# A change to a kernel

A Trainium2 kernel in raw Bass. Each change is traced through the code before it is run; then its result is given, and at the end why.

## The inputs

The reference program's inputs, by name, type and shape:

~~~text
x: float32 [16, 128, 128]
ctx_768: float32 [16, 77, 96]
mask_BxS_bk0: bool [16, 128]
g_xattn: float32 [2]
g_ffn: float32 [2]
L0_xattn_wq: float32 [128, 128]
L0_xattn_bq: float32 [128]
L0_xattn_wk: float32 [96, 128]
L0_xattn_bk: float32 [128]
L0_xattn_wv: float32 [96, 128]
L0_xattn_bv: float32 [128]
L0_xattn_wo: float32 [128, 128]
L0_xattn_bo: float32 [128]
L0_ffn_w1: float32 [8, 512, 128]
L0_ffn_w2: float32 [8, 128, 256]
L0_ffn_router_w: float32 [8, 128]
L1_xattn_Wq: float32 [128, 128]
L1_xattn_Wkv: float32 [256, 96]
L1_ffn_W_r: float32 [128, 128]
L1_ffn_W_k: float32 [128, 128]
L1_ffn_W_v: float32 [128, 128]
L1_ffn_mu_r: float32 [128]
L1_ffn_mu_k: float32 [128]
~~~

## The kernel

This version passes the check below. Parts that the changes do not touch are left out, as marked.

~~~python
from contextlib import ExitStack
import concourse.bass as bass
from concourse import mybir
F32 = mybir.dt.float32
F32R = mybir.dt.float32r
U8 = mybir.dt.uint8
ALU = mybir.AluOpType
ACT = mybir.ActivationFunctionType
AX = mybir.AxisListType
P = 128
KM = 64
KR = 16
LN_EPS = 1e-5
def flamingo_kernel(nc, x, ctx_768, mask_BxS_bk0, g_xattn, g_ffn, wq0, bq0, wk0, bk0, wv0, bv0, wo0, bo0,
                    w1, w2, router_w, wq1, wkv1, w_r, w_k, w_v, mu_r, mu_k, out):
    B, S, D = x.shape
    _, S2, DC = ctx_768.shape
    E, I2, _ = w1.shape
    I = I2 // 2
    H = 16
    DH = D // H
    SCALE = float(DH) ** -0.5
    NR = S2 - KM
# ... lines 24 to 29 stand in the diff
    with ExitStack() as ctx:
        def sb(name, shape, dt=F32, stack=ctx):
# ... lines 32 to 41 stand in the diff
        veps = sb("veps", [P, B])
        rstd_valid = sb("rstd_valid", [P, B])
        neg_half = sb("neg_half", [P, B])
        bns = sb("bns", [P, B, 2, 3])
        st = sb("st", [P, 3, B])
        ident = sb("ident", [P, P])
        tg = sb("tg", [P, 4])
# ... lines 49 to 54 stand in the diff
        bq_col = sb("bq_col", [P, 1])
        wo_tg = sb("wo_tg", [P, D])
        bias_bc = sb("bias_bc", [P, D])
        wq1T = sb("wq1T", [P, D])
        valid = sb("valid", [P, B])
# ... lines 60 to 74 left out
        def finish_stats(dve, stats_step):
            even, odd = bns[:, :, 0, :], bns[:, :, 1, :]
            dve.tensor_tensor(st[:, 0, :], even[:, :, 1], odd[:, :, 1], ALU.subtract).then_inc(stats_step, 1)
            dve.tensor_tensor(st[:, 1, :], even[:, :, 1], odd[:, :, 1], ALU.add).then_inc(stats_step, 1)
            dve.tensor_tensor(st[:, 2, :], even[:, :, 2], odd[:, :, 2], ALU.add).then_inc(stats_step, 1)
            dve.wait_ge(stats_step, 3)
            dve.tensor_scalar(mv[:, :, 0], st[:, 1, :], 0.5, None, ALU.mult).then_inc(stats_step, 1)
            dve.scalar_tensor_tensor(st[:, 0, :], st[:, 0, :], 0.25, st[:, 0, :], ALU.mult, ALU.mult
                                     ).then_inc(stats_step, 1)
            dve.wait_ge(stats_step, 5)
            dve.scalar_tensor_tensor(mv[:, :, 1], st[:, 2, :], 1.0 / D, st[:, 0, :], ALU.mult, ALU.add
                                     ).then_inc(stats_step, 1)
        def finish_rstd(pool, stats_step, eps_added):
            pool.wait_ge(stats_step, 6)
            pool.tensor_scalar(veps[:], mv[:, :, 1], LN_EPS, 1.0, ALU.add, ALU.mult).then_inc(eps_added, 1)
            pool.wait_ge(eps_added, 1)
# ... lines 91 to 106 stand in the diff
        sm = sb("sm", [P, 2, H])
        rc = sb("rc", [P, 2, H])
        rx = sb("rx", [P, 2, P])
        with ExitStack() as su:
            yrep = sb("yrep", [DC, B, 2, P], stack=su)
            w1_sb = sb("w1_sb", [P, E, 4, P], stack=su)
            wk01 = sb("wk01", [DC, 2, D], stack=su)
            wv01 = sb("wv01", [DC, 2, D], stack=su)
            w2_sb = sb("w2_sb", [P, E, I], stack=su)
            wq1_sb = sb("wq1_sb", [P, D], stack=su)
            wkv_sb = sb("wkv_sb", [P, 2, DC], stack=su)
# ... lines 118 to 122 left out
            bo_row = sb("bo_row", [1, D], stack=su)
            bo_tg = sb("bo_tg", [1, D], stack=su)
            ones_row = sb("ones_row", [1, P], stack=su)
            g_sb = sb("g_sb", [P, 4], stack=su)
            mask_u8 = sb("mask_u8", [B, P], U8, stack=su)
# ... lines 128 to 134 stand in the diff
            w_loaded = [sem(f"w_loaded{i}", su) for i in range(E // 2)]
            zeroed = sem("zeroed", su)
            ident_ready = sem("ident_ready", su)
            masks_step = sem("masks_step", su)
            yT_done = sem("yT_done", su)
# ... lines 140 to 156 left out
            stats = sem("stats", su)
            stats_step = sem("stats_step", su)
            eps_added = sem("eps_added", su)
            bias_done = sem("bias_done", su)
            SMALL = 19
            YG = [range(0, 6), range(6, 12), range(12, B)]
# ... lines 163 to 169 stand in the diff
                        (ffn_sb[:, 0, :], w_r), (ffn_sb[:, 1, :], w_k), (ffn_sb[:, 2, :], w_v),
                        (router_sb[:], router_w), (mask_u8[:], mask_BxS_bk0),
                        (bq_col[:], bq0.rearrange("(d o) -> d o", o=1)),
                        (bk_col[:], bk0.rearrange("(d o) -> d o", o=1)),
                        (bv_col[:], bv0.rearrange("(d o) -> d o", o=1)),
# ... lines 175 to 178 left out
                    ):
                        sp.dma_start(dst, src).then_inc(small_loaded, 16)
                    for q in range(NQ):
                        sp.dma_start(xs[:, 4 * q:4 * q + 4, :], x_dram[:, 4 * q:4 * q + 4, :]).then_inc(x_loaded[q], 16)
                    for pair in range(E // 2):
                        es = slice(2 * pair, 2 * pair + 2)
                        sp.dma_start(w1_sb[:, es], w1[es].rearrange("e (k o) i -> o e k i", o=P)
                                     ).then_inc(w_loaded[pair], 16)
                        sp.dma_start(w2_sb[:, es], w2[es].rearrange("e h i -> h e i")).then_inc(w_loaded[pair], 16)
                @block.gpsimd
                def _(pool):
                    pool.memset(ident[:], 0.0).then_inc(zeroed, 1)
                    pool.memset(head_mask[:], 1.0).then_inc(zeroed, 1)
                    pool.memset(main_mask[:], 1.0).then_inc(zeroed, 1)
# ... lines 193 to 202 left out
                    pool.affine_select(out=ident[:], in_=ident[:], compare_op=ALU.not_equal, fill=1.0, base=0,
                                       pattern=[[-1, P]], channel_multiplier=1).then_inc(ident_ready, 1)
                    n = 0
                    for mask, step, pat in ((head_mask, DH, [[-DH, H]]), (main_mask, P // 2, [[-P // 2, 2], [0, DH]]),
                                            (rest_mask, KR, [[-KR, 8]])):
                        pool.affine_select(out=mask[:], in_=mask[:], compare_op=ALU.is_ge, fill=0.0, base=0,
                                           pattern=pat, channel_multiplier=1).then_inc(masks_step, 1)
                        n += 1
                        pool.wait_ge(masks_step, n)
                        pool.affine_select(out=mask[:], in_=mask[:], compare_op=ALU.is_ge, fill=0.0, base=step - 1,
                                           pattern=[[-s, c] for s, c in pat], channel_multiplier=-1
                                           ).then_inc(masks_step, 1)
# ... lines 215 to 217 left out
                    for base in (0, -E):
                        pool.affine_select(out=sel_f, in_=sel_f, compare_op=ALU.not_equal, fill=1.0, base=base,
                                           pattern=[[-1, E], [0, P]], channel_multiplier=1).then_inc(masks_step, 1)
                        n += 1
                        pool.wait_ge(masks_step, n)
# ... lines 223 to 230 stand in the diff
                    finish_rstd(pool, stats_step, eps_added)
                @block.tensor
                def _(pe):
                    pe.wait_ge(ident_ready, 1)
                    pe.wait_ge(y_loaded, 16)
                    for n, group in enumerate(YG):
                        for i, b in enumerate(group):
                            mm = pe.transpose(pbank(n)[0:DC, i * S2:(i + 1) * S2], y_sb[:, b, :], ident[0:S2, 0:S2])
                        mm.then_inc(yT_done, 1)
                    pe.wait_ge(small_loaded, 16 * SMALL)
                    pe.wait_ge(mask_float, 1)
                    pe.transpose(pbank(3)[:, 0:128], wq1_sb[:], ident[:])
                    for i in range(2):
                        pe.transpose(pbank(3)[0:DC, 128 + 128 * i:256 + 128 * i], wkv_sb[:, i, :], ident[:])
                    pe.transpose(pbank(3)[:, 384:384 + B], mask_f, ident[0:B, 0:B])
                    pe.transpose(pbank(3)[:, 400:400 + E], router_sb[:], ident[0:E, 0:E]).then_inc(small_T, 1)
                    for i in range(3):
                        mm = pe.transpose(pbank(4)[:, 128 * i:128 * i + 128], ffn_sb[:, i, :], ident[:])
                    mm.then_inc(small_T, 1)
# ... lines 250 to 252 left out
                    for layer in range(2):
                        for group in YG:
                            if n >= 3:
                                pe.wait_ge(k_copied, n - 2)
                            w = len(group) * S2
                            pe.matmul(pbank(5 + n % 3)[:, 0:w], wk01[:, layer, :],
# ... lines 259 to 261 left out
                    for b in range(B):
                        if b >= 2:
                            pe.wait_ge(v_copied_dve if b % 2 else v_copied_act, b // 2)
                        for part in range(2):
                            mm = pe.matmul(pbank(b % 2)[:, 256 * part:256 * part + 256], yrep[:, b, part, :],
                                           wv01[:], start=True, stop=True)
                        mm.then_inc(v_done, 1)
# ... lines 269 to 272 left out
                    for pair in range(E // 2):
                        pe.wait_ge(w_loaded[pair], 32)
                        for g in range(3):
# ... lines 276 to 280 left out
                            for i in range(4):
                                src = (w1_sb[:, 2 * pair + g, i, :] if g < 2 else
                                       w2_sb[:, 2 * pair + i // 2, P * (i % 2):P * (i % 2) + P])
                                mm = pe.transpose(pbank(3 + n % 2)[:, P * i:P * i + P], src, ident[:])
                            mm.then_inc(wT_done, 1)
                            n += 1
                @block.scalar
                def _(act):
                    act.wait_ge(small_loaded, 16 * SMALL)
                    act.activation(tg[:], g_sb[:], ACT.Tanh).then_inc(tg_ready, 1)
                    for n, group in enumerate(YG):
                        act.wait_ge(yT_done, n + 1)
                        act.copy(yT[:, group[0]:group[-1] + 1, :],
                                 pbank(n)[0:DC, 0:len(group) * S2]).then_inc(yT_copied, 1)
                    act.wait_ge(small_T, 1)
                    act.copy(wk01[:, 1, :], pbank(3)[0:DC, 128:256]).then_inc(small_copied, 1)
                    act.copy(wv01[:, 1, :], pbank(3)[0:DC, 256:384]).then_inc(small_copied, 1)
                    act.copy(wq1T[:], pbank(3)[:, 0:128]).then_inc(small_copied, 1)
                    act.copy(valid[:], pbank(3)[:, 384:384 + B])
                    act.wait_ge(zeroed, 12)
                    act.copy(routerh[:, 0:E], pbank(3)[:, 400:400 + E]).then_inc(router_high, 1)
                    act.wait_ge(small_T, 2)
                    act.copy(w_rT[:], pbank(4)[:, 0:128])
                    act.copy(w_kT[:], pbank(4)[:, 128:256])
                    act.copy(w_vT[:], pbank(4)[:, 256:384]).then_inc(small_copied, 1)
                    n = 0
                    for layer in range(2):
                        for group in YG:
                            act.wait_ge(k_done, n + 1)
                            act.activation(kT[:, layer, group[0]:group[-1] + 1, :],
                                           pbank(5 + n % 3)[:, 0:len(group) * S2], ACT.Identity,
                                           bias=bk_col[:] if layer == 0 else 0.0).then_inc(k_copied, 1)
                            n += 1
                    for b in range(0, B, 2):
                        act.wait_ge(v_done, b + 1)
                        act.copy(vc[:, b].rearrange("p a l d -> p (a l d)"), pbank(0)).then_inc(v_copied_act, 1)
                    act.wait_ge(bias_done, 1)
                    act.copy(bias_bc[:], pbank(2)[:, 0:D])
                    for n in range(3 * E // 2):
                        pair, g = n // 3, n % 3
                        act.wait_ge(wT_done, n + 1)
                        act.copy(w1h[:, 2 * pair + g, :] if g < 2 else
                                 w2h[:, 2 * pair:2 * pair + 2].rearrange("p e k d -> p (e k d)"),
                                 pbank(3 + n % 2)).then_inc(wT_high, 1)
                @block.vector
# ... lines 326 to 331 stand in the diff
                    dve.tensor_scalar(wo_tg[:], wo_sb[:], tg[:, 0:1], None, ALU.mult).then_inc(scaled, 1)
                    dve.tensor_scalar(bo_tg[:], bo_row[:], tg[0:1, 0:1], None, ALU.mult).then_inc(scaled, 1)
                    dve.tensor_scalar(bv_bc, ones_pp, bv_col[:, 0:1], None, ALU.mult).then_inc(scaled, 1)
                    dve.wait_ge(yT_copied, 3)
                    dve.tensor_copy(yrep[:, :, 0, :].rearrange("c b (r k) -> c b r k", r=2),
                                    yT[:, :, 0:KM].unsqueeze(2).to_broadcast([DC, B, 2, KM])).then_inc(yrep_ready, 1)
                    dve.tensor_copy(yrep[:, :, 1, :].rearrange("c b (r k) -> c b r k", r=8)[:, :, :, 0:NR],
                                    yT[:, :, KM:S2].unsqueeze(2).to_broadcast([DC, B, 8, NR])).then_inc(yrep_ready, 1)
# ... lines 340 to 342 left out
                    for b in range(B):
# ... lines 344 to 349 left out
                        dve.bn_stats(bns[:, b].rearrange("p a s -> p (a s)"), xs[:, b, :]).then_inc(stats, 1)
                    dve.wait_ge(stats, B)
# ... lines 352 to 358 left out
        def attention(layer):
            with ExitStack() as at:
                def s_(name):
                    return sem(f"{name}{layer}", at)
                xn_ready = s_("xn_ready")
                bias_added = s_("bias_added")
                xnT_done = s_("xnT_done")
                xnT_ready = s_("xnT_ready")
                q_done = s_("q_done")
                q_ready = s_("q_ready")
# ... lines 369 to 375 stand in the diff
                part_sum = s_("part_sum")
                sum_ready = s_("sum_ready")
                recip_ready = s_("recip_ready")
                rx_ready = s_("rx_ready")
                rT_done = s_("rT_done")
                rT_ready = s_("rT_ready")
                pT_done = s_("pT_done")
                pT_ready = s_("pT_ready")
# ... lines 384 to 390 stand in the diff
                stats_step = s_("stats_step")
                eps_added = s_("eps_added")
                tile_xs = xs[:].rearrange("p (g u) d -> p g u d", u=2)
                tile_mv = mv[:].rearrange("p (g u) s -> p g u s", u=2)
                tile_bns = bns[:].rearrange("p (g u) a s -> p g u (a s)", u=2)
                tile_rstd = rstd[:].rearrange("p (g u) -> p g u", u=2)
# ... lines 397 to 418 stand in the diff
                    with eng.Fori(2, B // 2 - 1) as g:
                        for u in range(2):
                            body(g, u, 2 * g + u)
                    for t in range(B - 2, B + 3):
                        body(t // 2, t % 2, t)
                def stage(t, k):
                    return not isinstance(t, int) or k <= t < B + k
                with nc.Block() as block:
# ... lines 427 to 513 stand in the diff
                                    pe.matmul(out_ps, oT[:, u, :], wo_tg[:], start=True, stop=True
# ... lines 515 to 541 stand in the diff
                                    act.activation(part, part, ACT.Exp, scale=SCALE).then_inc(exp_done, 1)
                                    if n == 1 and stage(t, 2) and layer == 1:
                                        act.wait_ge(pv_done, t - 1)
                                        act.copy(oT[:, u, :], o_ps).then_inc(oT_ready, 1)
                            elif stage(t, 2) and layer == 1:
                                act.wait_ge(pv_done, t - 1)
                                act.copy(oT[:, u, :], o_ps).then_inc(oT_ready, 1)
                        slots(act, body)
                    @block.vector
                    def _(dve):
                        def normalise(g, u, t):
                            factor = tile_rstd if layer == 0 else tile_rstd_valid
                            dve.tensor_scalar(xn[:, u, :], tile_xs[:, g, u, :], tile_mv[:, g, u, 0:1],
                                              factor[:, g, u:u + 1], ALU.subtract, ALU.mult).then_inc(xn_ready, 1)
# ... lines 556 to 609 stand in the diff
                                dve.wait_ge(sum_ready, t)
                                dve.reciprocal(rc[:, v, :], sm[:, v, :]).then_inc(recip_ready, 1)
                                dve.wait_ge(recip_ready, t)
                                if layer == 0 and stage(t, 3):
                                    dve.wait_ge(rT_done, t - 2)
                                dve.tensor_scalar(rx[:, v, :].rearrange("p (h d) -> p h d", h=H),
                                                  rc[:, v, :].unsqueeze(2).to_broadcast([P, H, DH]),
                                                  1.0 if layer == 0 else tg[:, 1:2], None, ALU.mult
                                                  ).then_inc(rx_ready, 1)
                        if layer == 1:
                            dve.tensor_tensor(rstd_valid[:], rstd[:], valid[:], ALU.mult).then_inc(factor_ready, 1)
# ... lines 621 to 623 left out
                        dve.wait_ge(stats, B)
                        finish_stats(dve, stats_step)
        attention(0)
        with ExitStack() as mo:
# ... lines 628 to 632 left out
            sg = pT[:, 0:1024].rearrange("p (u n) -> p u n", u=2)
# ... lines 634 to 650 left out
            xn_ready = sem("m_xn_ready", mo)
# ... lines 652 to 672 left out
            res_done = sem("m_res_done", mo)
            stats = sem("m_stats", mo)
# ... lines 675 to 704 left out
            with nc.Block() as block:
                @block.tensor
                def _(pe):
                    def inner(q, j, n):
                        e, half = j // 2, j % 2
                        if not (isinstance(n, int) and n < 2):
# ... lines 711 to 713 left out
                        for ps, off in ((gate_ps(j), half * P), (up_ps(j), I + half * P)):
                            wh, wl = w1h[:, e, off:off + P], w1l[:, e, off:off + P]
                            pe.matmul(ps, wl, xTh[:, q, :], start=True, stop=False)
                            pe.matmul(ps, wh, xTl[:, q, :], start=False, stop=False)
                            mm = pe.matmul(ps, wh, xTh[:, q, :], start=False, stop=True)
                        mm.then_inc(h_done, 1)
                    def spread(q, j, n):
                        if not (isinstance(n, int) and n < 2):
# ... lines 722 to 726 left out
                    def outer(q, j, n):
                        e, half, u = j // 2, j % 2, j % 4
                        pe.wait_ge(y_low, n + 1)
                        if j == 0 and not (isinstance(q, int) and q == 0):
# ... lines 731 to 743 left out
                    def prepare(g, piece):
                        if piece == 1:
                            pe.wait_ge(xn_ready, 4 * g + 4)
                            if not isinstance(g, int):
                                pe.wait_ge(res_done, g - 1)
                            for i in range(4):
                                mm = pe.transpose(col_ps[:, P * i:P * i + P], xm[:, i, :], ident[:])
                            mm.then_inc(xT_done, 1)
# ... lines 752 to 759 left out
                        if piece == 4:
                            pe.wait_ge(lgT_ready, g + 1)
                            for i in range(4):
                                mm = pe.transpose(col_ps[:, P * i:P * i + P], lgT[:, P * i:P * i + P], ident[:])
                            mm.then_inc(routed, 1)
                        if piece == 9:
                            pe.wait_ge(comb_ready, g + 1)
                            for i in range(4):
                                mm = pe.transpose(row_ps[0:2 * E, P * i:P * i + P], comb2[:, i, :], ident[:])
                            mm.then_inc(combT_done, 1)
                    def finish(q, j):
                        if isinstance(q, int) and j < LAG:
                            outer(q, UNITS - LAG + j, q * UNITS + UNITS - LAG + j)
                        if j == 4:
                            pe.wait_ge(oT_ready, q + 1)
                            pe.wait_ge(route_step, STEPS * q + STEPS)
                            for i in range(4):
                                mm = pe.transpose(col_ps[:, P * i:P * i + P], om[:, P * i:P * i + P], ident[:])
                            mm.then_inc(o_done, 1)
                    program(pe, unit, prepare, finish)
                @block.scalar
                def _(act):
                    def high(j, n):
# ... lines 783 to 785 left out
                        act.copy(yh[:, j % 4, :], yv[:, j % 2, :]).then_inc(y_high, 1)
# ... lines 787 to 791 left out
                    def prepare(g, piece):
                        if piece == 1:
                            act.wait_ge(xT_done, g + 1)
                            act.copy(xTh[:, g, :], col_ps).then_inc(xT_high, 1)
                        if piece == 3:
                            act.wait_ge(lgT_done, g + 1)
                            act.copy(lgT[:], row_ps).then_inc(lgT_ready, 1)
# ... lines 799 to 801 left out
                        if piece == 9:
                            act.wait_ge(combT_done, g + 1)
                            act.copy(combT[0:2 * E, g, :], row_ps[0:2 * E, :]).then_inc(combT_ready, 1)
                    def finish(q, j):
                        if isinstance(q, int) and j == 0:
                            high(UNITS - 1, q * UNITS + UNITS - 1)
                        if j == 2:
                            act.wait_ge(down_done, q * UNITS + UNITS)
                            act.copy(om, mo_ps).then_inc(oT_ready, 1)
# ... lines 811 to 822 left out
                def _(dve):
                    def unit(q, j, n):
                        u = j % 2
                        dve.wait_ge(silu_done, n + 1)
                        dve.tensor_tensor(au[:, u, :], sg[:, u, :], up_ps(j), ALU.mult).then_inc(up_done, 1)
# ... lines 828 to 831 left out
                        dve.tensor_tensor(yv[:, u, :], au[:, u, :], cb_ps, ALU.mult).then_inc(y_done, 1)
                    def prepare(g, piece):
# ... lines 834 to 838 left out
                        if piece == 0:
                            for i in range(4):
                                dve.tensor_scalar(xm[:, i, :], q_xs[:, g, i, :], q_mv[:, g, i, 0:1],
                                                  q_rstd[:, g, i:i + 1], ALU.subtract, ALU.mult).then_inc(xn_ready, 1)
# ... lines 843 to 871 left out
                    def finish(q, j):
                        if j == 5:
                            dve.wait_ge(o_done, q + 1)
                            dve.tensor_tensor(q_xs[:, q], q_xs[:, q], col_ps.rearrange("p (i d) -> p i d", i=4),
                                              ALU.add).then_inc(res_done, 1)
                            dve.wait_ge(res_done, q + 1)
                            dve.wait_ge(silu_done, UNITS)
                            for i in range(4):
                                dve.bn_stats(q_bns[:, q, i, :], q_xs[:, q, i, :]).then_inc(stats, 1)
                    program(dve, unit, prepare, finish)
                    dve.wait_ge(stats, B)
                    finish_stats(dve, stats_step)
        attention(1)
        with ExitStack() as ff:
            xn = sb("xn_f", [P, 2, 4, D], stack=ff)
            xT = sb("xT_f", [P, 2, 4, P + 1], stack=ff)
            pr = sb("prev_r", [P, 2, 512], stack=ff)
# ... lines 889 to 896 left out
            xn_ready = sem("f_xn_ready", ff)
# ... lines 898 to 908 left out
            res_done = sem("f_res_done", ff)
            with nc.Block() as block:
# ... lines 911 to 914 left out
                def _(dve):
                    def mix(n):
# ... lines 917 to 919 left out
                        for i in range(4):
                            b = 4 * n + i
                            dve.tensor_scalar(xn[:, u, i, :], xs[:, b, :], mv[:, b, 0:1], rstd[:, b:b + 1],
                                              ALU.subtract, ALU.mult).then_inc(xn_ready, 1)
# ... lines 924 to 926 left out
                        for dst, col in ((pr, 2), (pk, 3)):
                            dve.tensor_scalar(dst[:, u, :].rearrange("p (i t) -> p i t", i=4), prev,
                                              mus[:, col:col + 1], None, ALU.mult).then_inc(prev_ready, 1)
# ... lines 930 to 962 left out
                def _(pe):
                    def first(n):
# ... lines 965 to 967 left out
                        for i in range(4):
                            pe.wait_ge(xn_ready, 4 * n + i + 1)
                            mm = pe.transpose(pbank(u)[:, P * i:P * i + P], xn[:, u, i, :], ident[:])
# ... lines 971 to 978 left out
                    def second(n):
# ... lines 980 to 986 left out
                        for i in range(4):
                            mm = pe.transpose(pbank(u)[:, P * i:P * i + P], ov[:, u, P * i:P * i + P], ident[:])
# ... lines 989 to 995 left out
                def _(act):
                    def gather(n):
                        u = n % 2
                        act.wait_ge(xT_done, n + 1)
                        if n >= 2:
                            act.wait_ge(mix_ready, 2 * (n - 1))
                        act.copy(xT[:, u, :, 1:P + 1], pbank(u).rearrange("p (i t) -> p i t", i=4)
                                 ).then_inc(xT_ready, 1)
# ... lines 1004 to 1024 left out
def kernel(**inputs):
# ... lines 1026 to 1035 left out
    shape = inputs["x"].shape
# ... lines 1037 to 1040 left out
~~~

## The check

Each version is built for the chip and then run in the instruction-level simulator with its race detector on. The run must end, and the outputs must be finite and agree with the reference within bounds. A version can fail by a data race, a semaphore race, a deadlock, NaN or inf, wrong values, a read of memory that it has not written, or a refusal by the build. The simulator fills memory that was never written with NaN and refuses most reads of bytes that still belong to an earlier tile. The race detector takes semaphore waits and drains, with what follows from them, as order. Queue order serves between TensorE's matmuls and transposes, except in the row-tile case below; on another engine it does not order a compute instruction's write after an earlier compute instruction's read, whatever the distance. It also counts as data races, when nothing orders them, two engines on one PSUM bank and 32-partition quadrant, reads included; two matmuls from different row tiles of one tiling mode into one bank and quadrant; and two Pool instructions in which different Q7 cores both read or both write the same 16 partitions, the cores being counted from each operand's start partition. A wait on an engine's compute instruction covers its earlier compute instructions. Most reads of SBUF or PSUM bytes last written under another tensor's name are refused, padding included.

## Change 1, to the kernel above

~~~diff
--- before.py
+++ after.py
@@ -24,6 +24,8 @@
     MAIN, REST = H * KM, H * KR
     COLS = MAIN + REST
     CH = COLS // P
+    RG = P // 32
+    HG = H // RG
     CM = MAIN // P
     NQ = B // 4
     assert S == P and D == P and H * DH == P and 0 < NR <= KR and B % 4 == 0 and E == 8 and I == 2 * P
@@ -32,10 +34,10 @@
             return stack.enter_context(nc.sbuf_tensor(name, shape, dt))
         def sem(name, stack=ctx):
             return stack.enter_context(nc.semaphore(name))
-        bank = [ctx.enter_context(nc.psum_tensor(f"bank{i}", [P, 512], F32)) for i in range(5)]
-        scores_ps = ctx.enter_context(nc.psum_tensor("scores_ps", [P, 3 * 512], F32))
+        bank = [ctx.enter_context(nc.psum_tensor(f"bank{i}", [P, 512], F32)) for i in range(4)]
+        scores_ps = ctx.enter_context(nc.psum_tensor("scores_ps", [P, 4 * 512], F32))
         def pbank(i):
-            return bank[i][:, :] if i < 5 else scores_ps[:, (i - 5) * 512:(i - 4) * 512]
+            return bank[i][:, :] if i < 4 else scores_ps[:, (i - 4) * 512:(i - 3) * 512]
         xs = sb("xs", [P, B, D])
         mv = sb("mv", [P, B, 2])
         rstd = sb("rstd", [P, B])
@@ -49,6 +51,7 @@
         kT = sb("kT", [P, 2, B, S2])
         vc = sb("vc", [P, B, 2, 2, D])
         head_mask = sb("head_mask", [P, H])
+        group_mask = sb("group_mask", [P, HG])
         main_mask = sb("main_mask", [P, 2 * DH])
         rest_mask = sb("rest_mask", [P, 8])
         wq0_sb = sb("wq0_sb", [P, D])
@@ -91,16 +94,14 @@
             pool.tensor_tensor(rstd[:], veps[:], neg_half[:], ALU.pow)
         x_dram = x.rearrange("b t d -> t b d")
         out_dram = out.rearrange("b t d -> t b d")
-        kbd = sb("kbd", [P, 2, COLS])
-        vbd = sb("vbd", [P, 2, COLS + P])
+        kbd = sb("kbd", [P, 2, HG * S2])
+        vbd = sb("vbd", [P, 2, (CM + RG) * 32])
         pr = sb("pr", [P, 2, COLS])
         pT = sb("pT", [P, COLS])
         work = sb("work", [P, 4, 2, D])
         xn, xnT, qT, tmp = (work[:, i] for i in range(4))
         oT = sb("oT", [P, 2, P])
         rT = sb("rT", [P, 2, P])
-        mxm = sb("mxm", [P, 2, H])
-        mxr = sb("mxr", [P, 2, H])
         mx = sb("mx", [P, 2, H])
         smm = sb("smm", [P, 2, H])
         smr = sb("smr", [P, 2, H])
@@ -128,7 +129,7 @@
             yT = pr[0:DC, 0, 0:B * S2].rearrange("p (b k) -> p b k", b=B)
             mask_f = tmp[0:B, 0, :]
             bv_bc, ones_pp = rx[:, 0, :], rx[:, 1, :]
-            y_sb = kbd[0:S2].rearrange("p u c -> p (u c)")[:, 0:B * DC].rearrange("p (b c) -> p b c", b=B)
+            y_sb = sb("y_sb", [S2, B, DC], stack=su)
             sel_f = pT[:, 0:E * P].rearrange("p (e t) -> p e t", e=E)
             y_loaded = sem("y_loaded", su)
             small_loaded = sem("small_loaded", su)
@@ -163,7 +164,7 @@
             with nc.Block() as block:
                 @block.sync
                 def _(sp):
-                    sp.dma_start(y_sb, ctx_768.rearrange("b k c -> k b c")).then_inc(y_loaded, 16)
+                    sp.dma_start(y_sb[:], ctx_768.rearrange("b k c -> k b c")).then_inc(y_loaded, 16)
                     for dst, src in (
                         (wk01[:, 0, :], wk0), (wv01[:, 0, :], wv0), (wq0_sb[:], wq0), (wo_sb[:], wo0),
                         (wq1_sb[:], wq1), (wkv_sb[:], wkv1.rearrange("(l o) c -> o l c", l=2)),
@@ -223,8 +224,6 @@
                     pool.tensor_copy(sel[:], sel_f)
                     pool.memset(combT[:].bitcast(F32), 0.0)
                     pool.memset(vbd[:], 0.0)
-                    pool.wait_ge(yT_done, 3)
-                    pool.memset(kbd[:], 0.0)
                     pool.wait_ge(yrep_ready, 2)
                     pool.wait_ge(k_done, 6)
                     pool.memset(pr[:], 0.0)
@@ -326,6 +325,8 @@
                 def _(dve):
                     dve.wait_ge(small_loaded, 16 * SMALL)
                     dve.tensor_copy(mask_f, mask_u8[:]).then_inc(mask_float, 1)
+                    dve.wait_ge(masks_step, 6)
+                    dve.tensor_reduce(group_mask[:], head_mask[:].rearrange("p (g h) -> p h g", g=RG), AX.X, ALU.add)
                     dve.tensor_scalar(mus[:, 2:4], mus[:, 0:2], -1.0, 1.0, ALU.mult, ALU.add)
                     dve.wait_ge(tg_ready, 1)
                     dve.wait_ge(zeroed, 12)
@@ -369,7 +370,6 @@
                 kbd_ready = s_("kbd_ready")
                 vbd_ready = s_("vbd_ready")
                 scored = s_("scored")
-                part_max = s_("part_max")
                 max_ready = s_("max_ready")
                 shifted = s_("shifted")
                 exp_done = s_("exp_done")
@@ -384,7 +384,7 @@
                 pv_done = s_("pv_done")
                 oT_ready = s_("oT_ready")
                 out_done = s_("out_done")
-                scaled_out = s_("scaled_out")
+                out_read = s_("out_read")
                 factor_ready = s_("factor_ready")
                 res_done = s_("res_done")
                 stats = s_("stats")
@@ -397,22 +397,24 @@
                 tile_rstd_valid = rstd_valid[:].rearrange("p (g u) -> p g u", u=2)
                 tile_kT = kT[:, layer].rearrange("p (g u) k -> p g u k", u=2)
                 tile_vc = vc[:].rearrange("p (g u) a l d -> p g u a l d", u=2)
-                xn_ps = bank[0][:, 0:P]
-                rT_ps = bank[0][:, P:2 * P]
-                q_ps = bank[0][:, 2 * P:3 * P]
-                o_ps = bank[1][:, 0:P]
-                out_ps = bank[1][:, P:2 * P]
-                GROUPS = [(0, 4), (4, 8), (8, CH)]
+                xn_ps, rT_ps = bank[0][:, 0:P], bank[0][:, P:2 * P]
+                o_ps, out_ps, q_ps = (bank[1][:, P * i:P * i + P] for i in range(3))
+                GROUPS = [(bank[2], 0, range(0, CM, 2)), (bank[3], 0, range(1, CM, 2)), (bank[0], 2 * P, range(CM, CH))]
+                def t_after(t, n):
+                    return not isinstance(t, int) or t >= n
+                sc = scores_ps[:].rearrange("p (g c) -> p g c", g=RG)[:, :, 0:HG * S2].rearrange(
+                    "p g (h k) -> p g h k", h=HG)
                 def pr_main(u):
-                    return pr[:, u, 0:MAIN].rearrange("p (h k) -> p h k", h=H)
+                    return pr[:, u, 0:MAIN].rearrange("p (g h k) -> p g h k", g=RG, h=HG)
                 def pr_rest(u):
-                    return pr[:, u, MAIN:COLS].rearrange("p (h k) -> p h k", h=H)[:, :, 0:NR]
+                    return pr[:, u, MAIN:COLS].rearrange("p (g h k) -> p g h k", g=RG, h=HG)[:, :, :, 0:NR]
                 def parts(u):
-                    return pr_main(u)[:, 0:H // 2], pr_main(u)[:, H // 2:H], pr_rest(u)
-                def parts_by_head(m, u):
-                    return m[:, u, 0:H // 2], m[:, u, H // 2:H], m[:, u, :]
-                sc_main = scores_ps[:, 0:MAIN].rearrange("p (h k) -> p h k", h=H)
-                sc_rest = scores_ps[:, MAIN:COLS].rearrange("p (h k) -> p h k", h=H)[:, :, 0:NR]
+                    return pr_rest(u), pr_main(u)[:, 0:RG // 2], pr_main(u)[:, RG // 2:RG]
+                def score_parts():
+                    return sc[:, :, :, KM:S2], sc[:, 0:RG // 2, :, 0:KM], sc[:, RG // 2:RG, :, 0:KM]
+                def max_parts(u):
+                    m = mx[:, u, :].rearrange("p (g h) -> p g h", g=RG)
+                    return m, m[:, 0:RG // 2], m[:, RG // 2:RG]
                 def slots(eng, body):
                     for t in range(4):
                         body(t // 2, t % 2, t)
@@ -427,87 +429,96 @@
                     @block.gpsimd
                     def _(pool):
                         def body(g, u, t):
+                            if stage(t, 3):
+                                xt = tile_xs[:, g - 2 + u, 1 - u, :]
+                                pool.wait_ge(out_read, t - 2)
+                                if layer == 0:
+                                    pool.wait_ge(bias_added, t - 2)
+                                pool.tensor_tensor(xt, xt, tmp[:, 1 - u, :], ALU.add).then_inc(res_done, 1)
                             if stage(t, 0):
                                 if stage(t, 2):
-                                    pool.wait_ge(scored, t - 1)
-                                src = tile_kT[:, g, u, :]
+                                    pool.wait_ge(scored, 2 * (t - 1))
                                 pool.tensor_tensor(
-                                    kbd[:, u, 0:MAIN].rearrange("p (h k) -> p h k", h=H),
-                                    src[:, 0:KM].unsqueeze(1).to_broadcast([P, H, KM]),
-                                    head_mask[:].unsqueeze(2).to_broadcast([P, H, KM]), ALU.mult).then_inc(kbd_ready, 1)
-                                pool.tensor_tensor(
-                                    kbd[:, u, MAIN:COLS].rearrange("p (h k) -> p h k", h=H)[:, :, 0:NR],
-                                    src[:, KM:S2].unsqueeze(1).to_broadcast([P, H, NR]),
-                                    head_mask[:].unsqueeze(2).to_broadcast([P, H, NR]), ALU.mult).then_inc(kbd_ready, 1)
+                                    kbd[:, u, :].rearrange("p (h k) -> p h k", h=HG),
+                                    tile_kT[:, g, u, :].unsqueeze(1).to_broadcast([P, HG, S2]),
+                                    group_mask[:].unsqueeze(2).to_broadcast([P, HG, S2]), ALU.mult).then_inc(kbd_ready, 1)
+                            if stage(t, 0):
+                                if layer == 0:
+                                    pool.wait_ge(xn_ready, t + 1)
+                                    pool.tensor_tensor(tile_xs[:, g, u, :], tile_xs[:, g, u, :], bias_bc[:],
+                                                       ALU.add).then_inc(bias_added, 1)
                                 if stage(t, 2):
                                     pool.wait_ge(pv_done, t - 1)
                                 v = tile_vc[:, g, u, :, layer, :]
                                 pool.tensor_tensor(
-                                    vbd[:, u, 0:CM * (P + 2 * DH)].rearrange("p (c w) -> p c w", c=CM)[:, :, 0:2 * DH],
-                                    v[:, 0, :].rearrange("p (c r) -> p c r", c=CM),
-                                    main_mask[:].unsqueeze(1).to_broadcast([P, CM, 2 * DH]), ALU.mult
+                                    vbd[:, u, 0:CM * 32].rearrange("p (j a w) -> p j a w", j=RG, w=2 * DH)[:, :, 0:4:3, :],
+                                    v[:, 0, :].rearrange("p (j a w) -> p j a w", j=RG, w=2 * DH),
+                                    main_mask[:].unsqueeze(1).unsqueeze(1).to_broadcast([P, RG, 2, 2 * DH]), ALU.mult
                                 ).then_inc(vbd_ready, 1)
                                 pool.tensor_tensor(
-                                    vbd[:, u, MAIN:MAIN + 2 * (P + 8 * DH)].rearrange("p (c w) -> p c w", c=2)[
-                                        :, :, 0:8 * DH].rearrange("p c (h d) -> p c h d", h=8),
+                                    vbd[:, u, CM * 32:(CM + RG) * 32].rearrange("p (c h d) -> p c h d", c=2, h=8),
                                     v[:, 1, :].rearrange("p (c h d) -> p c h d", c=2, h=8),
                                     rest_mask[:].unsqueeze(1).unsqueeze(3).to_broadcast([P, 2, 8, DH]), ALU.mult
                                 ).then_inc(vbd_ready, 1)
-                                if layer == 0:
-                                    pool.wait_ge(xn_ready, t + 1)
-                                    pool.tensor_tensor(tile_xs[:, g, u, :], tile_xs[:, g, u, :], bias_bc[:],
-                                                       ALU.add).then_inc(bias_added, 1)
                         slots(pool, body)
                         finish_rstd(pool, stats_step, eps_added)
                     @block.tensor
                     def _(pe):
+                        def transpose_chunks(u, n):
+                            ps, c0, chunks = GROUPS[n]
+                            for i, c in enumerate(chunks):
+                                mm = pe.transpose(ps[:, c0 + P * i:c0 + P * i + P], pr[:, u, P * c:P * c + P], ident[:])
+                            mm.then_inc(pT_done, 1)
                         def body(g, u, t):
                             if stage(t, 0):
                                 pe.wait_ge(xn_ready, t + 1)
-                                if stage(t, 1):
-                                    pe.wait_ge(q_ready, t)
-                                if stage(t, 3) and layer == 0:
-                                    pe.wait_ge(rT_ready, t - 2)
+                                if stage(t, 3):
+                                    pe.wait_ge(pT_ready, 3 * (t - 2))
+                                    if layer == 0:
+                                        pe.wait_ge(rT_ready, t - 2)
                                 pe.transpose(xn_ps, xn[:, u, :], ident[:]).then_inc(xnT_done, 1)
                             if stage(t, 2):
                                 pe.wait_ge(exp_done, 3 * (t - 1))
                                 if stage(t, 3):
                                     pe.wait_ge(pT_ready, 3 * (t - 2))
-                                for n, (c0, c1) in enumerate(GROUPS):
-                                    for c in range(c0, c1):
-                                        mm = pe.transpose(bank[2 + n][:, P * (c - c0):P * (c - c0) + P],
-                                                          pr[:, u, P * c:P * c + P], ident[:])
-                                    mm.then_inc(pT_done, 1)
+                                transpose_chunks(u, 0)
                             if stage(t, 0):
                                 pe.wait_ge(xnT_ready, t + 1)
-                            if stage(t, 2) and layer == 0:
-                                pe.wait_ge(rx_ready, t - 1)
-                                if not stage(t, 0):
-                                    pe.wait_ge(q_ready, B)
-                                pe.transpose(rT_ps, rx[:, u, :], ident[:]).then_inc(rT_done, 1)
-                            if stage(t, 0):
+                                if stage(t, 3):
+                                    pe.wait_ge(out_read, t - 2)
                                 pe.matmul(q_ps, wq0_sb[:] if layer == 0 else wq1T[:], xnT[:, u, :],
                                           start=True, stop=True).then_inc(q_done, 1)
                             if stage(t, 2):
+                                transpose_chunks(u, 1)
+                                if not stage(t, 0) and layer == 0:
+                                    pe.wait_ge(rT_ready, t - 2)
+                                transpose_chunks(u, 2)
+                                if layer == 0:
+                                    pe.wait_ge(rx_ready, t - 1)
+                                    pe.transpose(rT_ps, rx[:, u, :], ident[:]).then_inc(rT_done, 1)
                                 pe.wait_ge(vbd_ready, 2 * (t - 1))
-                                if stage(t, 3):
+                                if stage(t, 0):
+                                    pe.wait_ge(q_ready, t + 1)
+                                elif stage(t, 3):
                                     pe.wait_ge(out_read, t - 2)
-                                for n, (c0, c1) in enumerate(GROUPS):
+                                for n in range(3):
                                     pe.wait_ge(pT_ready, 3 * (t - 2) + n + 1)
-                                    for c in range(c0, c1):
-                                        mm = pe.matmul(o_ps, vbd[:, u, P * c:P * c + P], pT[:, P * c:P * c + P],
-                                                       start=(c == 0), stop=(c == CH - 1))
+                                    for j in range(RG):
+                                        w = 2 * j + n if n < 2 else CM + j
+                                        c = 4 * n + j if n < 2 else CM + j // 2
+                                        mm = pe.matmul(o_ps[32 * j:32 * j + 32, :], vbd[:, u, 32 * w:32 * w + 32],
+                                                       pT[:, P * c:P * c + P], start=(n == 0), stop=(n == 2))
                                 mm.then_inc(pv_done, 1)
                             if stage(t, 0):
                                 pe.wait_ge(q_ready, t + 1)
-                                pe.wait_ge(kbd_ready, 2 * (t + 1))
-                                if stage(t, 1):
-                                    pe.wait_ge(shifted, 3 * t)
-                                for c0 in range(0, COLS, 512):
-                                    c1 = min(c0 + 512, COLS)
-                                    mm = pe.matmul(scores_ps[:, c0:c1], qT[:, u, :], kbd[:, u, c0:c1],
-                                                   start=True, stop=True)
-                                mm.then_inc(scored, 1)
+                                pe.wait_ge(kbd_ready, t + 1)
+                                for r in range(RG):
+                                    if r % 2 == 0 and stage(t, 1):
+                                        pe.wait_ge(shifted, 3 * (t - 1) + 2 + r // 2)
+                                    mm = pe.matmul(scores_ps[:, 512 * r:512 * r + HG * S2], qT[32 * r:32 * r + 32, u, :],
+                                                   kbd[32 * r:32 * r + 32, u, :], start=True, stop=True)
+                                    if r % 2 == 1:
+                                        mm.then_inc(scored, 1)
                             if stage(t, 2):
                                 pe.wait_ge(oT_ready, t - 1)
                                 if layer == 0:
@@ -515,27 +526,37 @@
                                               ).then_inc(out_done, 1)
                                 else:
                                     pe.transpose(out_ps, oT[:, u, :], ident[:]).then_inc(out_done, 1)
-                        out_read = res_done if layer == 0 else scaled_out
                         slots(pe, body)
                     @block.scalar
                     def _(act):
+                        def gather(t, n):
+                            ps, c0, chunks = GROUPS[n]
+                            act.wait_ge(pT_done, 3 * (t - 2) + n + 1)
+                            act.copy(pT[:, 4 * P * n:4 * P * n + P * len(chunks)], ps[:, c0:c0 + P * len(chunks)]
+                                     ).then_inc(pT_ready, 1)
                         def body(g, u, t):
                             if stage(t, 0):
                                 act.wait_ge(xnT_done, t + 1)
                                 act.copy(xnT[:, u, :], xn_ps).then_inc(xnT_ready, 1)
+                            if stage(t, 3) and layer == 0:
+                                act.wait_ge(out_done, t - 2)
+                                if t_after(t, 5):
+                                    act.wait_ge(res_done, t - 4)
+                                act.copy(tmp[:, 1 - u, :], out_ps).then_inc(out_read, 1)
                             if stage(t, 2):
                                 if stage(t, 3):
                                     act.wait_ge(pv_done, t - 2)
-                                for n, (c0, c1) in enumerate(GROUPS):
-                                    act.wait_ge(pT_done, 3 * (t - 2) + n + 1)
-                                    act.copy(pT[:, P * c0:P * c1], bank[2 + n][:, 0:P * (c1 - c0)]).then_inc(pT_ready, 1)
+                                gather(t, 0)
                             if stage(t, 0):
                                 act.wait_ge(q_done, t + 1)
                                 act.activation(qT[:, u, :], q_ps, ACT.Identity,
                                                bias=bq_col[:] if layer == 0 else 0.0).then_inc(q_ready, 1)
-                            if stage(t, 2) and layer == 0:
-                                act.wait_ge(rT_done, t - 1)
-                                act.copy(rT[:, u, :], rT_ps).then_inc(rT_ready, 1)
+                            if stage(t, 2):
+                                gather(t, 1)
+                                gather(t, 2)
+                                if layer == 0:
+                                    act.wait_ge(rT_done, t - 1)
+                                    act.copy(rT[:, u, :], rT_ps).then_inc(rT_ready, 1)
                             if stage(t, 1):
                                 for n, part in enumerate(parts(1 - u)):
                                     act.wait_ge(shifted, 3 * (t - 1) + n + 1)
@@ -556,54 +577,42 @@
                         def body(g, u, t):
                             v = 1 - u
                             if stage(t, 1):
-                                dve.wait_ge(scored, t)
-                                dve.tensor_reduce(mxm[:, v, :], sc_main, AX.X, ALU.max).then_inc(part_max, 1)
-                                dve.tensor_reduce(mxr[:, v, :], sc_rest, AX.X, ALU.max).then_inc(part_max, 1)
-                            if stage(t, 3):
-                                xt = tile_xs[:, g - 2 + u, v, :]
+                                for half in range(2):
+                                    dve.wait_ge(scored, 2 * (t - 1) + half + 1)
+                                    dve.tensor_reduce(max_parts(v)[1 + half],
+                                                      sc[:, RG // 2 * half:RG // 2 * half + RG // 2], AX.X, ALU.max
+                                                      ).then_inc(max_ready, 1)
+                            if stage(t, 3) and layer == 1:
                                 dve.wait_ge(out_done, t - 2)
-                                if layer == 0:
-                                    dve.wait_ge(bias_added, t - 2)
-                                    dve.tensor_tensor(xt, xt, out_ps, ALU.add).then_inc(res_done, 1)
-                                else:
-                                    dve.tensor_tensor(tmp[:, v, :], out_ps, rx[:, v, :], ALU.mult
-                                                      ).then_inc(scaled_out, 1)
+                                if t_after(t, 5):
+                                    dve.wait_ge(res_done, t - 4)
+                                dve.tensor_tensor(tmp[:, v, :], out_ps, rx[:, v, :], ALU.mult).then_inc(out_read, 1)
                             if stage(t, 1):
-                                dve.wait_ge(part_max, 2 * t)
-                                dve.tensor_tensor(mx[:, v, :], mxm[:, v, :], mxr[:, v, :], ALU.max
-                                                  ).then_inc(max_ready, 1)
-                            if stage(t, 3):
-                                if layer == 0:
-                                    dve.wait_ge(res_done, t - 2)
-                                    dve.wait_ge(pT_ready, 3)
-                                    dve.bn_stats(tile_bns[:, g - 2 + u, v, :], xt).then_inc(stats, 1)
-                                else:
-                                    dve.wait_ge(scaled_out, t - 2)
-                                    dve.tensor_tensor(xt, xt, tmp[:, v, :], ALU.add).then_inc(res_done, 1)
-                            if stage(t, 1):
-                                dve.wait_ge(max_ready, t)
+                                dve.wait_ge(max_ready, 2 * t)
                                 if stage(t, 3):
                                     dve.wait_ge(pT_done, 3 * (t - 2))
-                                for part, ps, m in zip(parts(v), (sc_main[:, 0:H // 2], sc_main[:, H // 2:H], sc_rest),
-                                                       parts_by_head(mx, v)):
-                                    dve.tensor_tensor(part, ps, m.unsqueeze(2).to_broadcast([P, *part.shape[1:]]),
+                                for part, ps, m in zip(parts(v), score_parts(), max_parts(v)):
+                                    dve.tensor_tensor(part, ps, m.unsqueeze(3).to_broadcast(list(part.shape)),
                                                       ALU.subtract).then_inc(shifted, 1)
-                            if stage(t, 3) and layer == 1:
-                                dve.wait_ge(res_done, t - 2)
-                                dve.wait_ge(pT_ready, 3)
-                                dve.bn_stats(tile_bns[:, g - 2 + u, v, :], xt).then_inc(stats, 1)
                             if stage(t, -1) and stage(t, 0):
                                 if stage(t, 1):
                                     dve.wait_ge(xnT_done, t)
                                 normalise(g + u, v, t + 1)
                             if stage(t, 1):
+                                dve.wait_ge(exp_done, 3 * (t - 1) + 1)
+                                dve.tensor_reduce(smr[:, v, :].rearrange("p (g h) -> p g h", g=RG), pr_rest(v), AX.X,
+                                                  ALU.add).then_inc(part_sum, 1)
                                 dve.wait_ge(exp_done, 3 * t)
-                                dve.tensor_reduce(smm[:, v, :], pr_main(v), AX.X, ALU.add).then_inc(part_sum, 1)
-                                dve.tensor_reduce(smr[:, v, :], pr_rest(v), AX.X, ALU.add).then_inc(part_sum, 1)
+                                dve.tensor_reduce(smm[:, v, :].rearrange("p (g h) -> p g h", g=RG), pr_main(v), AX.X,
+                                                  ALU.add).then_inc(part_sum, 1)
                             if stage(t, 2) and layer == 0:
                                 dve.wait_ge(pv_done, t - 1)
                                 dve.wait_ge(rT_ready, t - 1)
                                 dve.tensor_tensor(oT[:, u, :], o_ps, rT[:, u, :], ALU.mult).then_inc(oT_ready, 1)
+                            if stage(t, 3):
+                                dve.wait_ge(res_done, t - 2)
+                                dve.wait_ge(pT_ready, 3)
+                                dve.bn_stats(tile_bns[:, g - 2 + u, v, :], tile_xs[:, g - 2 + u, v, :]).then_inc(stats, 1)
                             if stage(t, 1):
                                 dve.wait_ge(part_sum, 2 * t)
                                 dve.tensor_tensor(sm[:, v, :], smm[:, v, :], smr[:, v, :], ALU.add).then_inc(sum_ready, 1)
~~~

### Trace

1. The diff, hunk by hunk.
 - Constants: RG = 4, HG = 4. With P = 128, H = 16, DH = 8: MAIN = 1024, REST = 256, COLS = 1280, CH = 10, CM = 8.
 - PSUM: `bank` has 4 entries and `scores_ps` has 4 banks; `pbank(4)` is now scores bank 0.
 - SBUF: `group_mask` [P, 4] is new; `kbd` shrinks to [P, 2, 4*S2] and `vbd` to [P, 2, 384]; `mxm` and `mxr` go.
 - Setup: `y_sb` gets its own tensor. Pool loses `wait_ge(yT_done, 3)` and the `kbd` memset. DVE builds `group_mask` after `masks_step` 6.
 - Semaphores: `part_max` and `scaled_out` go; `out_read` is a semaphore.
 - Attention bank map: bank 0 holds xn, rT and chunk group 2 (columns 256 to 511); bank 1 holds o, out and q; banks 2 and 3 hold chunk groups 0 and 1.
 - Pool: residual add from `tmp`, grouped `kbd`, compact `vbd`.
 - PE: row-tiled scores, column-tiled PV, split transposes. ACT: `gather`, copy of out to `tmp`. DVE: half maxima, reordered parts.

2. Bank count and space. 4 + 4 = 8 PSUM banks, as 5 + 3 before; `pbank(5 + n % 3)` maps to scores banks 1 to 3, as distinct as before. In SBUF, `vbd` drops from 11264 to 3072 bytes per partition, and `kbd` from 10240 to at most 2560. The old view of `y_sb` fitted inside `kbd`, so the new one takes at most 10240. No growth in total.

3. Who writes `kbd` before its first read? The Pool product covers `kbd[:, u, :]` entirely, [P, 4, S2], so the dropped memset is not needed. The dropped `yT_done` wait guarded only the bytes of the old `y_sb`, and the memset of `pr` still waits for `yrep_ready` 2 and `k_done` 6, the readers of `yT`. Closed.

4. `group_mask`. `head_mask[p, h]` is 1 where p // 8 == h. The view "p (g h) -> p h g" summed over g gives 1 where (p // 8) % 4 == h. The three masks take two `masks_step` increments each, so 6 means the masks are ready; lines 215 to 217 are left out but the printed sel_f increments come later on Pool. The reader is Pool in a later block.

5. PV values. `vbd[:, u, 0:256]` as (j a w) with j = 4, w = 16 gives a = 4; `0:4:3` picks a = 0 and 3. Window 2j holds heads 4j, 4j+1 in its first 16 columns; window 2j+1 holds heads 4j+2, 4j+3 in its last 16. The others stay zero from the memset. `gather(t, n)` puts chunk 2j + n at pT position 4n + j, and the matmul uses `c = 4 * n + j`. For j = 3, n = 1: window 7, position 7, chunk 7, heads 14 and 15, rows 112 to 127. The rest: window 8 + j, position 8 + j // 2; j = 3 gives columns 352 to 383, heads 12 to 15, in chunk 9. Consistent.

6. Could the `start` flags spoil a partial sum in bank 1? The Trainium skill's PSUM page says a first matmul clears bits of the whole bank on its quadrants. Each j stays in its own quadrant, starts at n = 0, and no q or out matmul is issued between n = 0 and n = 2. Harmless.

7. Row-tiled scores. Rows 32r to 32r+31 of qT and `kbd` go to scores bank r, so different row tiles never share a bank. At t = 1, r = 0 waits `shifted` 2 (rest and first half read), and r = 2 waits 3. The rest read touches all banks and is part 1, so it is covered. DVE reads half 0 after `scored` 1, while PE fills banks 2 and 3. Ordered.

8. Bank 1 in layer 0. q matmul at t = 3 waits `out_read` 1 (ACT's out copy); DVE's o read was covered by `oT_ready` 1 in slot 2, and `q_ready` 3 covers ACT's q read. The PV matmul at t = 3 waits `q_ready` 4. The out matmul waits `oT_ready`, after DVE's o read. At t = B, PV falls to `out_read` B-2. In layer 1 the same counts hold with ACT and DVE exchanged.

9. `tmp` reuse: at t = 5 the writer waits `res_done` 1, the add made in slot 3 from the same half. Pool waits `out_read` t-2 before reading. At t = 3 and 4 the halves are fresh. Covered.

10. Bank 0, layer 0, start of slot. At t = 3 the xn transpose waits `xn_ready` 4, `pT_ready` 3 and `rT_ready` 1, so ACT's earlier reads of bank 0 are over. `transpose_chunks(u, 2)` comes after `xnT_ready` t+1, ACT's xn read. For t = B the added `rT_ready` B-2 wait covers the drain. These writes are guarded.

11. Bank 0, rest of the slot: is ACT's read of group 2 finished before PE writes rT? At t = 2, PE runs `transpose_chunks(u, 2)`, which writes bank 0 columns 256 to 511 and raises `pT_done` to 3. The next PE lines are `pe.wait_ge(rx_ready, t - 1)` and `pe.transpose(rT_ps, rx[:, u, :], ident[:])`, into bank 0 columns 128 to 255. Meanwhile ACT, in `gather(t, 2)`, waits `pT_done` 3 and copies bank 0 columns 256 to 511.

12. Does `rx_ready` 1 imply that gather? It is raised by DVE in slot 1, after `recip_ready` 1 and the sums, which depend on `exp_done` 3. ACT's exps for that tile precede slot 2's gathers, so nothing leads from gather 2 to `rx_ready` 1. PE's first `pT_ready` 3 wait at t = 2 is the PV loop's n = 2 wait, after the rT transpose. Waits before the rT transpose cover only gathers of previous slots. So PE's write and ACT's read share bank 0 and all four quadrants with no order.

13. Could disjoint columns excuse it? The PSUM page of the Trainium skill says two engines on one bank and quadrant collide whatever the address. The pattern repeats at every t from 2 to B+1 in layer 0. Before the change group 2 sat in bank 4, apart from rT.

14. Weighing. Values, masks, accumulation, scores, bank 1 and `tmp` all hold together. The missing order between ACT's copy of group 2 and PE's rT transpose is structural, appearing first at t = 2 of layer 0, before any output is compared. The forecast is a data race in the form of a PSUM bank conflict.

Verdict before the run: it fails with a data race (chance of passing: 4 in 100).

### Result

The version failed with a data race.

~~~text
PsumBankConflict: PSUM bank conflict (core 0): Activation READ(bank0) and the earlier PE WRITE(bank0) both use PSUM bank 0, partitions 0-31, and nothing orders them: the earlier instruction is PE instruction #137 and engine Activation is only synchronized with PE instructions through #136.
Prior Instruction I-674 :  PE Matmult wait:S[rx_ready0]>=1 out=[dt.float32@bank0_set+128:[[512, 128], [1, 128]]] in=[dt.float32@ident_set:[[128, 128], [1, 128]], dt.float32@rx_set:[[256, 128], [1, 128]]] start_tensor_calc=True stop_tensor_calc=True is_transpose=True tile_size=(128, 128) tile_position=(0, 0)  update:S[rT_done0]++1
Current Instruction I-1078 : ACT TensorCopy wait:S[pT_done0]>=3 out=[dt.float32@pT_set+1024:[[1280, 128], [1, 256]]] in=[dt.float32@bank0_set+256:[[512, 128], [1, 256]]]  update:S[pT_ready0]++1
~~~

## Trying a fix

Step 12 of the trace found this: the message's PE instruction #137 is the rT transpose into `bank0` waiting `rx_ready0` 1, and the Activation copy waiting `pT_done0` 3 is `gather(t, 2)`. PE needs `pT_ready` 3 * (t - 1) before that transpose.

~~~diff
--- before.py
+++ after.py
@@ -495,4 +495,5 @@
                                 transpose_chunks(u, 2)
                                 if layer == 0:
+                                    pe.wait_ge(pT_ready, 3 * (t - 1))
                                     pe.wait_ge(rx_ready, t - 1)
                                     pe.transpose(rT_ps, rx[:, u, :], ident[:]).then_inc(rT_done, 1)
~~~

After slot t's three gathers `pT_ready` stands at 3 * (t - 1), so the rT transpose follows ACT's read of group 2. ACT raises that count before it waits for `rT_done`, and its gathers need only PE work issued earlier, so no cycle arises. Space is unchanged. The printed waits on the other banks hold when recounted; the remaining risk is a fault in left-out lines that the first one hid. Chance of passing: 88 in 100.

The patched version passed the check.

The pass confirms that waiting for `pT_ready` 3 * (t - 1) orders the rT transpose after ACT's group 2 copy; the patched version was not run on a chip. It cures the race and keeps the change. In layer 0 that transpose, and PV parts 0 and 1 behind it in PE's queue, now wait for all three gathers of the slot. The forecast's cycle argument omits ACT's Pool wait, `res_done` t - 4, from t = 5; Pool raises that count in slot t - 2, so it closes no cycle.

## Why change 1 failed

The deciding rule, in the check and the Trainium skill's PSUM page, is that two engines need order per bank and 32-partition quadrant, disjoint columns included. Before the change group 2 lay in `bank[4]`, so no wait was needed between the two. That page reports `PSUM_COLLISION` and mostly wrong data for colliding reads, so a run on a chip would be harmed whenever the two overlap; the version was not run there.

The trace in hindsight. Steps 11 and 12 decided it, and step 13 supplies the bank rule and the old placement in bank 4. Recounted, and holding: `shifted` 2 and 3 at t = 1, `out_read` 1 and `q_ready` 4 at t = 3, `res_done` 1 at t = 5, and window 11 at columns 352 to 383. The patched version keeps the `tmp`, bank 1, row-tile and compact `vbd` lines, so its pass settles the doubts in steps 5 to 9 for the simulator. Step 4 leans slightly on left-out Pool lines for the `masks_step` count. The last sentence of step 8 is too wide: layer 1 exchanges only the readers of o and out, and ACT reads q in both layers.

To carry over. When PSUM regions move to other banks, list the accesses of PE, ACT and DVE to each bank and 32-partition quadrant, reads included, and check that something orders every two from different engines. A wait for one PE write does not cover a later PE write into the same bank and quadrant, and disjoint columns give no protection.
